# A change to a kernel

A Trainium2 kernel in raw Bass. Each change is traced through the code before it is run; then its result is given, and at the end why.

## The inputs

The reference program's inputs, by name, type and shape:

~~~text
x: float32 [2, 512, 128]
ctx_1024: float32 [2, 154, 128]
fside_Bx16xSxS2_0: float32 [2, 16, 512, 154]
fside_BxSxS2_0: float32 [2, 512, 154]
mask_BxS2_bk0: bool [2, 154]
mask_BxS2_ik0: int32 [2, 154]
g_xattn: float32 [4]
g_ffn: float32 [4]
L0_xattn_Wq: float32 [128, 1024]
L0_xattn_Wk: float32 [128, 1024]
L0_xattn_Wv: float32 [128, 1024]
L0_xattn_Wo: float32 [1024, 128]
L0_xattn_bo: float32 [128]
L0_ffn_router_w: float32 [32, 128]
L0_ffn_expert_weights: float32 [32, 128, 128]
L1_xattn_Wq: float32 [128, 128]
L1_xattn_bq: float32 [128]
L1_xattn_Wk: float32 [128, 128]
L1_xattn_bk: float32 [128]
L1_xattn_Wv: float32 [128, 128]
L1_xattn_bv: float32 [128]
L1_xattn_Wo: float32 [128, 128]
L1_xattn_bo: float32 [128]
L1_ffn_U1: float32 [128, 32]
L1_ffn_V1: float32 [32, 512]
L1_ffn_b1: float32 [512]
L1_ffn_U2: float32 [512, 32]
L1_ffn_V2: float32 [32, 128]
L1_ffn_b2: float32 [128]
L2_xattn_Wq: float32 [128, 128]
L2_xattn_bq: float32 [128]
L2_xattn_Wk: float32 [128, 128]
L2_xattn_bk: float32 [128]
L2_xattn_Wv: float32 [128, 128]
L2_xattn_bv: float32 [128]
L2_xattn_beta_risk: float32 []
L2_xattn_beta_prio: float32 []
L2_xattn_beta_impl: float32 []
L2_ffn_weight: float32 [128, 128]
L2_ffn_bias: float32 [128]
L3_xattn_q_w: float32 [128, 128]
L3_xattn_q_b: float32 [128]
L3_xattn_k_w: float32 [128, 128]
L3_xattn_k_b: float32 [128]
L3_xattn_v_w: float32 [128, 128]
L3_xattn_v_b: float32 [128]
L3_ffn_gate_w: float32 [16, 128]
L3_ffn_expert_bias: float32 [16]
L3_ffn_w1: float32 [16, 64, 128]
L3_ffn_b1: float32 [16, 64]
L3_ffn_w2: float32 [16, 128, 64]
L3_ffn_b2: float32 [16, 128]
L3_ffn_w3: float32 [16, 64, 128]
L3_ffn_b3: float32 [16, 64]
L3_ffn_sw1: float32 [128, 128]
L3_ffn_sb1: float32 [128]
L3_ffn_sw2: float32 [128, 128]
L3_ffn_sb2: float32 [128]
L3_ffn_sw3: float32 [128, 128]
L3_ffn_sb3: float32 [128]
~~~

## The kernel

This version passes the check below. Parts that the changes do not touch are left out, as marked.

~~~python
from contextlib import ExitStack
import concourse.bass as bass
from concourse import mybir
F32 = mybir.dt.float32
BF16 = mybir.dt.bfloat16
I32 = mybir.dt.int32
U32 = mybir.dt.uint32
U16 = mybir.dt.uint16
U8 = mybir.dt.uint8
ALU = mybir.AluOpType
ACT = mybir.ActivationFunctionType
AX = mybir.AxisListType
B, S, D, SK = 2, 512, 128, 154
KM, KR = 128, SK - 128
RR = 4 * KR
KP = 160
TILES = S // 128
# ... lines 18 to 60 stand in the diff
    for part in (stats, turn, project):
        part(0)
    for q in range(HALVES):
# ... lines 64 to 66 left out
        for i, part in enumerate((stats, turn, project)):
# ... lines 68 to 74 left out
def t_uses():
    keys = []
    for h in range(8):
# ... lines 78 to 95 stand in the diff
        keys.append(("ln", q))
    def project(q):
        if kind(q) in ("attn", "attn2") and q >= 2:
            keys.append(("q", q))
        elif kind(q) in ("moe0", "moe3"):
            keys.append(("logits", q))
        elif kind(q) == "lowrank":
# ... lines 103 to 109 stand in the diff
            keys.append(("q1", q))
        elif kind(q) == "attn2" and part == 0:
            keys.extend([("main", q), ("rem", q)])
        elif q == 10 and part == 2:
            keys.extend([("amax_t", q), ("amax_b", q)])
# ... lines 115 to 120 left out
def s_uses():
    keys = []
# ... lines 123 to 126 left out
def build(nc, t, out):
    T_USE = {key: (i % 2, i // 2) for i, key in enumerate(t_uses())}
    S_USE = {key: (i % 2, i // 2) for i, key in enumerate(s_uses())}
    P_KEYS = [(q, n) for q in range(HALVES) for n in range(UNITS[q // 2] if kind(q) == "attn" else
                                                           1 if kind(q) == "attn2" else 0)]
    P_USE = {key: i for i, key in enumerate(P_KEYS)}
# ... lines 133 to 138 stand in the diff
        def sb(name, shape, dt=F32):
            return ctx.enter_context(nc.sbuf_tensor(name, shape, dt))
        def ps(name, cols):
# ... lines 142 to 150 stand in the diff
        x = sb("x", [128, 8, D])
        ctxT = sb("ctxT", [128, B, KP])
# ... lines 153 to 162 left out
        scores_sb = sb("scores_sb", [128, 2, 4, SK])
# ... lines 164 to 166 left out
        mask1_u8 = masks[:, 3, 0:B * SK // 4].bitcast(U8)
        early = sb("early", [128, 4, 8, 128])
        wq0T, wk0, wv0, wo0 = (early[:, i] for i in range(4))
        routerT = sb("routerT", [128, E0])
        experts = sb("experts", [128, E0 * D])
# ... lines 172 to 178 stand in the diff
        u2 = sb("u2", [128, 4, 32])
        v2b = sb("v2b", [33, D])
        gate3T = sb("gate3T", [128, E3])
        b2_exp = sb("b2_exp", [3 * E3, D])
        bias1 = sb("bias1", [128, BR, 16, SK])
        phi = sb("phi", [128, 8, SK])
# ... lines 185 to 191 left out
        vm = {i: keyed[:, 640 * (i - 1):640 * (i - 1) + 1280].rearrange("p (b g c) -> p b g c", b=B, g=4)
              for i in (1, 3)}
        vr = {i: sb(f"vr{i}", [RR, B, 128]) for i in (1, 3)}
# ... lines 195 to 209 left out
        xn = sb("xn", [128, TILES, D])
        stats = sb("stats", [128, TILES, 6])
        meanvar = sb("meanvar", [128, TILES, 2])
        vareps = sb("vareps", [128, TILES])
        rstd = sb("rstd", [128, TILES])
# ... lines 215 to 221 stand in the diff
        spare = sb("spare", [128, 4])
        kT0 = pT[:, 0, 0:10, :].rearrange("p a c -> p (a c)").rearrange("p (h k) -> p h k", h=8)
        vT0 = pT[:, 0, 10:20, :].rearrange("p a c -> p (a c)").rearrange("p (h b k) -> p h b k", h=8, b=B)
        vT0_rem = pT[:, 1, 0:8, 0:B * RR].rearrange("p h (b c) -> p h b c", b=B)
# ... lines 226 to 253 left out
        psS = ps("psS", 2048)
        slot_view = psS[:, :].rearrange("p (s g c) -> p s g c", s=2, g=4)
        psT = [ps("psT0", 512), ps("psT1", 512)]
        psO = ps("psO", 512)
# ... lines 258 to 261 left out
        loaded = {n: sem(f"loaded_{n}") for n in LOADS}
        bias_loaded = [sem(f"bias_loaded{i}") for i in range(8)]
        t_full, t_free = ([sem(f"t_{w}{i}") for i in range(2)] for w in ("full", "free"))
        s_full, s_free = ([sem(f"s_{w}{i}") for i in range(2)] for w in ("full", "free"))
        m_full, m_free, o_full, o_free = (sem(n) for n in ("m_full", "m_free", "o_full", "o_free"))
        dve_done = sem("dve_done")
        pool_done = sem("pool_done")
        zeroed = sem("zeroed")
        consts_ready = sem("consts_ready")
        tanh_ready = sem("tanh_ready")
        eps_added = sem("eps_added")
        rstd_ready = sem("rstd_ready")
        xn_ready = sem("xn_ready")
        xnT_ready = sem("xnT_ready")
        max_ready = sem("max_ready")
        bias_exp_done = sem("bias_exp_done")
        rsum_ready = sem("rsum_ready")
        probs_ready = sem("probs_ready")
        split = sem("split")
        q_stacked = [sem(f"q_stacked{i}") for i in range(4)]
# ... lines 282 to 287 stand in the diff
        acc_first = sem("acc_first")
        mult_ready = sem("mult_ready")
        acc_added = sem("acc_added")
        acc_read = sem("acc_read")
        hidden_ready = sem("hidden_ready")
        q1_ready = sem("q1_ready")
        silu_ready = sem("silu_ready")
        y_done = sem("y_done")
        am_ready = sem("am_ready")
        quant_ready = sem("quant_ready")
        x_final = sem("x_final")
        stored = sem("stored")
        def t_bank(key):
            return psT[T_USE[key][0]]
# ... lines 302 to 305 left out
        def wait_t_full(eng, key):
            i, n = T_USE[key]
            eng.wait_ge(t_full[i], n + 1)
        def wait_t_read(eng, key):
            i, n = T_USE[key]
            eng.wait_ge(t_free[i], n + 1)
# ... lines 312 to 323 left out
        def wait_exp_done(eng, q, n):
            if layer(q) == 1:
                eng.wait_ge(bias_exp_done, BIAS_USE[q, n] + 1)
            elif kind(q) == "attn2":
                eng.wait_ge(exp_out, EXP_OUT[q])
            else:
                wait_s_read(eng, q, n)
# ... lines 331 to 347 left out
        def tile_of(q, n):
            return n // (UNITS[q // 2] // TILES), n % (UNITS[q // 2] // TILES)
        def copy_turned(eng, copy, q, n):
            tt, u = tile_of(q, n)
            nu = UNITS[q // 2] // TILES
            p, cols_of = tt // 2, slice(tt % 2 * 128, tt % 2 * 128 + 128)
            me = "scalar" if eng is nc.scalar else "vector"
            use = O_USE[q, p]
            if turned_by(q, n) == me:
                if use >= 2:
                    eng.wait_ge(o_full, use - 1)
                wait_t_full(eng, ("t", q, n))
                copy(pT[:, use % 2, 4 * u:4 * u + 4, cols_of],
                     t_bank(("t", q, n))[:, :].rearrange("p (g c) -> p g c", g=4)).then_inc(
                    t_free[T_USE["t", q, n][0]], 1)
            if u == nu - 1 and rem_turned_by(q) == me:
                if use >= 2:
                    eng.wait_ge(o_full, use - 1)
                eng.wait_ge(m_full, M_USE[q, tt] + 1)
                copy(pT[0:RR, use % 2, 4 * nu:5 * nu, cols_of],
                     psM[0:RR, 0:128 * nu].rearrange("p (u c) -> p u c", u=nu)).then_inc(m_free, 1)
        block = ctx.enter_context(nc.Block())
        @block.sync
        def _(sp):
            def load(name, dst, src):
                sp.dma_start(dst, src).then_inc(loaded[name], 16)
            load("const", const[:, :], t["const"])
            load("ctxT", ctxT[:, :, :], t["ctxT"])
            load("wk0", wk0[:, :, :], t["wk0"])
            load("wv0", wv0[:, :, :], t["wv0"])
            load("wq0T", wq0T[:, :, :], t["wq0T"])
# ... lines 379 to 385 stand in the diff
                sp.dma_start(bias1[:, i % BR, :, :], src).then_inc(bias_loaded[i], 16)
            for i in range(BR):
                load_bias(i)
            load("phi", phi[:, :, :], t["phi"].rearrange("(t p) k -> p t k", p=128))
# ... lines 390 to 398 left out
            def stack_keys(i):
                save_parts(("k", i), B * SK)
                src = t["parts"][:, :, 0:B * SK].rearrange("(a h d) n k -> h d a n k", h=2, d=8)
                for c, (_, part) in enumerate(PARTS):
                    for h in range(2):
                        r0 = 16 * c + 8 * h
                        sp.dma_start(ks[i][r0:r0 + 8, :, h, :], src[h, :, :, part, :]).then_inc(k_stacked[i], 16)
                sp.dma_start(ks[i][CR - 1:CR, :, :, :].rearrange("p a h k -> p (a h) k"),
                             mask_b[i][0:1, :].unsqueeze(1).broadcast_to([1, 16, B * SK])).then_inc(k_stacked[i], 16)
            def stack_queries(q):
# ... lines 409 to 411 left out
                if q >= 12:
                    wait_s_full(sp, q - 8, UNITS[6] - 1)
                src = t["parts"][:, :, :].rearrange("(a r) n c -> r a n c", r=16)
                for c, (part, _) in enumerate(PARTS):
                    sp.dma_start(qs[q % 2][16 * c:16 * c + 16, :, :], src[:, :, part, :]).then_inc(
# ... lines 417 to 440 left out
        def _(pe):
            mm = nc.tensor.matmul
            def begin_t(key):
                wait_t_free(pe, key)
                return t_bank(key)
            def end_t(ins, key):
                ins.then_inc(t_full[T_USE[key][0]], 1)
            def prepare0():
                pe.wait_ge(loaded["const"], 16)
# ... lines 450 to 457 left out
                for h in range(8):
                    key = ("a0", h)
                    bank = begin_t(key)
                    wait_t_read(pe, ("k0", h))
# ... lines 462 to 497 left out
            def scores(q, n):
# ... lines 499 to 511 left out
            def turn_probs(q, n):
# ... lines 513 to 518 left out
                if u == 0 and M_USE[q, tt] > 0:
                    pe.wait_ge(m_free, M_USE[q, tt])
                p = probs[:, P_USE[q, n] % NP]
                last = nc.tensor.transpose(psM[0:RR, 128 * u:128 * u + 128],
                                           p[:, KM:SK, :].rearrange("p k g -> p (k g)"), ident)
                if u == UNITS[q // 2] // TILES - 1:
                    last.then_inc(m_full, 1)
                bank = begin_t(key)
# ... lines 527 to 559 stand in the diff
                bank = begin_t(key)
                pe.wait_ge(o_free, use + 1)
                for c in range(2):
                    part = oT[:, use % 2, 128 * c:128 * c + 128]
                    o = bank[:, 128 * c:128 * c + 128]
                    if layer(q) == 1:
                        mm(o, part, wo1, start=True, stop=False)
                        last = mm(o, ones[0:1, :], bo1, start=False, stop=True)
# ... lines 568 to 581 stand in the diff
                bank = begin_t(key)
                w = rhs.shape[1]
                for tt in range(TILES):
                    last = mm(bank[:, w * tt:w * tt + w], lhs_of(tt), rhs, start=True, stop=True)
                end_t(last, key)
# ... lines 587 to 615 left out
            def moe3_out(q, n):
                if n == 0:
                    wait_s_read(pe, q, 0)
                    pe.wait_ge(o_free, O_USE[q, 0])
                else:
                    wait_t_read(pe, ("gb", q, n))
                src = h3[:, 0, :] if n == 0 else hg[:, n % 2, :]
                last = mm(psO[:, :], w2T[:, n, :], src, start=n == 0, stop=n == F3N - 1)
                last.then_inc(o_full if n == F3N - 1 else y_done, 1)
            def project(q):
# ... lines 626 to 639 left out
                elif k == "lowrank":
# ... lines 641 to 645 left out
                    end_t(mm(bank[0:32, :], u1[:, :], xnT[b][:, :], start=True, stop=True), key)
            def head(q):
                b, k = q % 2, kind(q)
                if k == "attn":
                    if layer(q) > 0:
# ... lines 651 to 657 stand in the diff
                    expert_unit(q, 0)
                    expert_unit(q, 1)
# ... lines 660 to 676 left out
            def turn(q):
                key = ("ln", q)
                bank = begin_t(key)
                pe.wait_ge(xn_ready, q + 1)
                for tt in range(TILES):
                    last = nc.tensor.transpose(bank[:, 128 * tt:128 * tt + 128], xn[:, tt, :], ident)
                end_t(last, key)
# ... lines 684 to 690 stand in the diff
                        pe.wait_ge(loaded["sq"], 16)
                        pe.wait_ge(loaded["rows"], 16)
# ... lines 693 to 736 left out
                        gate_spread(q, n + 1)
                        moe3_out(q, n)
# ... lines 739 to 745 stand in the diff
                elif k == "attn2":
                    wait_t_read(pe, ("main", q))
                    wait_t_read(pe, ("rem", q))
                    key = ("fin", q)
                    bank = begin_t(key)
# ... lines 751 to 760 left out
                elif k == "moe3":
# ... lines 762 to 764 left out
                    pe.wait_ge(o_free, O_USE[q, 0] + 1)
# ... lines 766 to 772 left out
        def _(dve):
# ... lines 774 to 780 left out
            def link(ins):
                tick(ins)
                settle()
            def copy(dst, src):
                return v.tensor_copy(dst, src)
            def free_t(ins, key):
                ins.then_inc(t_free[T_USE[key][0]], 1)
            def constants():
# ... lines 789 to 803 left out
                v.tensor_scalar(tg_bias[:, :], b_fp8, tg[:, X_SCALE[5]:X_SCALE[5] + 1], None,
                                ALU.mult).then_inc(consts_ready, 1)
                dve.wait_ge(consts_ready, 1)
            def prepare0():
# ... lines 808 to 811 left out
                for h in range(8):
                    key = ("v0", h)
                    wait_t_full(dve, key)
                    src = t_bank(key)[:, 0:B * KP].rearrange("p (b k) -> p b k", b=B)
# ... lines 816 to 827 left out
            def stats_of(q):
# ... lines 829 to 839 left out
                v.tensor_scalar(vareps[:, :], meanvar[:, :, 1], 1e-5, None, ALU.add).then_inc(eps_added, 1)
# ... lines 841 to 847 left out
            def add_to_x(q, key, tiles, width):
# ... lines 849 to 851 left out
                v.scalar_tensor_tensor(xs, t_bank(key)[:, 0:width], tg[:, X_SCALE[s]:X_SCALE[s] + 1], xs,
                                       ALU.mult, ALU.add).then_inc(t_free[T_USE[key][0]], 1)
                wait_t_read(dve, key)
            def maxima(q, n):
                b = q % 2
                ring = P_USE[q, n] % NP
                wait_s_full(dve, q, n)
                src = slot(q, n)[:, :, 0:SK]
                if layer(q) == 1:
                    tt, u = tile_of(q, n)
# ... lines 862 to 891 stand in the diff
                    elif what == "finish":
                        t0 = TILES * (q % 2) + 2 * n
                        add_to_x(q, ("fin", q, n), range(t0, t0 + 2), 256)
            def gating(q):
                first = kind(q) == "moe0"
# ... lines 897 to 949 left out
            def weigh(q, n):
# ... lines 951 to 954 left out
                src = slot(q, n).rearrange("p g (e d) -> p g e d", e=2)
# ... lines 956 to 965 left out
                v.tensor_tensor(dst.rearrange("p (g e d) -> p g e d", g=4, e=2), src, w, ALU.mult).then_inc(done, 1)
            def add_last(q, tt):
# ... lines 968 to 971 left out
                v.tensor_tensor(acc0[:, tile % 2, :], acc0[:, tile % 2, :], mult0[:, m % 2, :],
                                ALU.add).then_inc(acc_added, 1)
            def sum_experts(q, tt):
# ... lines 975 to 977 left out
                v.tensor_reduce(red0[:, :], acc0[:, tile % 2, :].rearrange("p (e d) -> p d e", e=8), AX.X,
                                ALU.add).then_inc(acc_read, 1)
# ... lines 980 to 989 left out
            def project(q):
                k = kind(q)
                if k in ("attn", "attn2") and q >= 2:
                    key = ("q", q)
                    wait_t_full(dve, key)
                    bias, dim = {1: (bq1, 8.0), 2: (bq2, 128.0), 3: (bq3, 8.0)}[layer(q)]
                    free_t(v.tensor_scalar(qT[:, :], t_bank(key)[:, :], bias, dim ** -0.5, ALU.add, ALU.mult), key)
                    if q in STACKS:
# ... lines 998 to 1001 left out
                        link(v.tensor_copy(parts[:, 1, :], left[:, :]))
                        v.tensor_tensor(parts[:, 2, :], left[:, :], parts[:, 1, :],
                                        ALU.subtract).then_inc(split, 1)
                elif k in ("moe0", "moe3"):
                    gating(q)
# ... lines 1007 to 1013 stand in the diff
                    wait_s_full(dve, q, 0)
                    if q == 8:
                        dve.wait_ge(loaded["phi"], 16)
                    sc = scores_sb[:, q % 2, :, :]
                    v.scalar_tensor_tensor(sc, phi[:, TILES * b:TILES * b + TILES, :], coef[:, 1:2],
                                           slot(q, 0)[:, :, 0:SK], ALU.mult, ALU.add).then_inc(
# ... lines 1020 to 1024 left out
            def moe3_hidden(q, n):
                use = (q - 14) * F3N + n
                wait_s_full(dve, q, n)
                dve.wait_ge(silu_ready, use + 1)
# ... lines 1029 to 1034 left out
                v.scalar_tensor_tensor(dst.rearrange("p (g c) -> p g c", g=2), slot(q, n)[:, 2:4, :], b3,
                                       a1[:, use % 2, :].rearrange("p (g c) -> p g c", g=2),
                                       ALU.add, ALU.mult).then_inc(s_free[S_USE[q, n][0]], 1)
# ... lines 1038 to 1044 left out
                elif n == 2 and q == 15:
                    dve.wait_ge(o_full, O_USE[14, 0] + 1)
                free_t(v.tensor_tensor(hg[:, n % 2, :], dst, t_bank(key)[:, :], ALU.mult), key)
# ... lines 1048 to 1054 stand in the diff
                            weigh(q, n)
                        if n % 4 == 0:
# ... lines 1057 to 1063 left out
                elif q == 10 and part == 2:
# ... lines 1065 to 1074 left out
                    v.tensor_scalar(am2[:, 2:4], ident[0:2, 0:2], am2[:, 0:1], None, ALU.mult).then_inc(am_ready, 1)
# ... lines 1076 to 1091 left out
                    for n in (0, *moe3_units(0)) if part == 0 else moe3_units(part):
                        moe3_hidden(q, n)
            def tail(q):
# ... lines 1095 to 1101 stand in the diff
                elif k == "fp8":
                    key = ("fin", q)
                    wait_t_full(dve, key)
                    xs = x[:, half.start:half.stop, :]
                    free_t(v.scalar_tensor_tensor(xs.rearrange("p t d -> p (t d)"), t_bank(key)[:, :], fsc[:, 6:7],
# ... lines 1107 to 1109 left out
                elif k == "moe3":
# ... lines 1111 to 1115 left out
                    v.scalar_tensor_tensor(xs, t_bank(key)[:, :], tg[:, s:s + 1], xs, ALU.mult,
                                           ALU.add).then_inc(x_final, 1)
# ... lines 1118 to 1126 left out
        def _(act):
            a = nc.scalar.activation
            def copy(dst, src):
                return a(dst, src, ACT.Copy)
            def free_t(ins, key):
                ins.then_inc(t_free[T_USE[key][0]], 1)
            def load(name, dst, src):
                act.dma_start(dst, src).then_inc(loaded[name], 16)
# ... lines 1135 to 1185 left out
            def turn(q):
                key = ("ln", q)
                wait_t_full(act, key)
                copy(xnT[q % 2][:, :], t_bank(key)[:, :]).then_inc(xnT_ready, 1)
                act.wait_ge(xnT_ready, q + 1)
                free_t(copy(spare[:, 0:1], t_bank(key)[:, 0:1]), key)
            def exps(q, n):
                ring = P_USE[q, n] % NP
                if P_USE[q, n] >= NP:
                    old = P_KEYS[P_USE[q, n] - NP]
# ... lines 1196 to 1225 stand in the diff
            def gate_exp(q):
                act.wait_ge(exp_in, EXP_IN[q])
                ne = E0 if q < 4 else E3
                a(ex[:, :, 0:ne], lsel[:, :, 0:ne] if q < 4 else lg[:, :, 0:ne], ACT.Exp,
                  scale=1.0 if q < 4 else -1.0).then_inc(exp_out, 1)
            def weigh(q, n):
# ... lines 1232 to 1238 left out
                src = slot(q, n).rearrange("p g c -> p (g c)")
# ... lines 1240 to 1243 left out
            def silu(q, n):
                use = (q - 14) * F3N + n
# ... lines 1246 to 1249 left out
                a(a1[:, use % 2, :].rearrange("p (g c) -> p g c", g=2), slot(q, n)[:, 0:2, :], ACT.Silu,
                  bias=b1).then_inc(silu_ready, 1)
            def project(q):
                if kind(q) in ("moe0", "moe3"):
                    gate_exp(q)
                elif kind(q) == "lowrank":
                    key = ("p1", q)
                    wait_t_full(act, key)
                    free_t(copy(p1, t_bank(key)[0:32, :]), key)
# ... lines 1259 to 1265 stand in the diff
                    weigh(q, 1)
                elif q == 6:
                    a(q1[32:33, :], xnT[0][32:33, :], ACT.Identity, scale=0.0, bias=1.0)
# ... lines 1269 to 1275 stand in the diff
                    a(oT3, psO[:, :], ACT.Identity, bias=sb2).then_inc(o_free, 1)
# ... lines 1277 to 1283 stand in the diff
                        act.wait_ge(zeroed, 2)
                    todo = PREP[3 * part:3 * part + 3] if q == 2 else []
# ... lines 1286 to 1290 left out
                elif k == "lowrank" and part == 0:
                    for n in range(2):
                        wait_s_full(act, q, n)
                        for c in range(2):
                            ins = a(hidden[:, 2 * n + c, :].rearrange("p (g c) -> p g c", g=2),
                                    slot(q, n)[:, 2 * c:2 * c + 2, :], ACT.Gelu_apprx_tanh,
                                    bias=fb1[:, 2 * n + c:2 * n + c + 1])
                            ins.then_inc(hidden_ready, 1)
                        act.wait_ge(hidden_ready, (q - 6) * 4 + 2 * n + 2)
                        copy(spare[:, 2:3], slot(q, n)[:, 0, 0:1]).then_inc(s_free[S_USE[q, n][0]], 1)
# ... lines 1301 to 1319 left out
        def _(pool):
# ... lines 1321 to 1325 left out
            def link(ins):
                chain[0] += 1
                ins.then_inc(pool_done, 1)
                pool.wait_ge(pool_done, chain[0])
            def split_keys(i):
# ... lines 1331 to 1333 left out
                rem = left[:, 0:n]
                link(g.tensor_copy(parts[:, 0, 0:n], rem))
                link(g.tensor_tensor(rem, rem, parts[:, 0, 0:n], ALU.subtract))
                link(g.tensor_copy(parts[:, 1, 0:n], rem))
                g.tensor_tensor(parts[:, 2, 0:n], rem, parts[:, 1, 0:n], ALU.subtract).then_inc(split, 1)
            def normalise(q, n):
                i = P_USE[q, n]
                pool.wait_ge(rsum_ready, P_READY.get(q, i + 1))
# ... lines 1342 to 1349 stand in the diff
                pool.wait_ge(eps_added, q + 1)
                g.tensor_tensor(rstd[:, :], vareps[:, :], expo[:, :], ALU.pow).then_inc(rstd_ready, 1)
            def add_quarters(q, first, last):
                for n in range(first, last):
# ... lines 1354 to 1362 left out
                    g.tensor_tensor(acc0[:, tile % 2, :], acc0[:, tile % 2, :], mult0[:, m % 2, :],
                                    ALU.add).then_inc(acc_added, 1)
# ... lines 1365 to 1381 stand in the diff
                        for b in range(B):
                            g.memset(qs[b][96:128, :, :], 1.0).then_inc(ones_set, 1)
                            pool.wait_ge(ones_set, b + 1)
                elif kind(q) == "moe0":
                    if q == 2 and part == 0:
                        pool.wait_ge(o_full, O_USE[1, 1] + 1)
                        g.memset(vm[1][:, :, :, :], 0.0)
                        g.memset(ks[3][:, :, :, :], 0.0)
                        g.memset(vm[3][:, :, :, :], 0.0).then_inc(zeroed, 1)
# ... lines 1391 to 1397 left out
def kernel(**inputs):
# ... lines 1399 to 1404 left out
    ctx_pad = np.zeros((128, B, KP), np.float32)
    ctx_pad[:, :, :SK] = i["ctx_1024"].transpose(2, 0, 1)
    const = np.concatenate([
# ... lines 1408 to 1415 stand in the diff
    def hidden_major(w, shared):
        both = np.concatenate([shared[None], w.reshape(E3 // 2, 128, 128)])
        return both.transpose(2, 0, 1)
    arrays = {
        "const": const, "pair_sel": pair_sel, "ctxT": ctx_pad,
# ... lines 1421 to 1449 left out
        "b2_exp": np.tile(i["L3_ffn_b2"], (3, 1)),
# ... lines 1451 to 1455 left out
    t["parts"] = nc.dram_tensor("parts_scratch", (128, 3, HT), BF16, kind="Internal").ap()
# ... lines 1457 to 1460 left out
~~~

## The check

Each version is built for the chip and then run in the instruction-level simulator with its race detector on. The run must end, and the outputs must be finite and agree with the reference within bounds. A version can fail by a data race, a semaphore race, a deadlock, NaN or inf, wrong values, a read of memory that it has not written, or a refusal by the build. The simulator fills memory that was never written with NaN and refuses most reads of bytes that still belong to an earlier tile. The race detector takes semaphore waits and drains, with what follows from them, as order. Queue order serves between TensorE's matmuls and transposes, except in the row-tile case below; on another engine it does not order a compute instruction's write after an earlier compute instruction's read, whatever the distance. It also counts as data races, when nothing orders them, two engines on one PSUM bank and 32-partition quadrant, reads included; two matmuls from different row tiles of one tiling mode into one bank and quadrant; and two Pool instructions in which different Q7 cores both read or both write the same 16 partitions, the cores being counted from each operand's start partition. A wait on an engine's compute instruction covers its earlier compute instructions. Most reads of SBUF or PSUM bytes last written under another tensor's name are refused, padding included.

## Change 1, to the kernel above

~~~diff
--- before.py
+++ after.py
@@ -18,43 +18,62 @@
 HALVES = 16
 HT = S
 BR = 3
-NP = 6
+NP = 5
 E0, E3 = 32, 16
 F3N = 1 + E3 // 2
+NB = 2
 NEG = -1.0e30
 KINDS = ["attn", "moe0", "attn", "lowrank", "attn2", "fp8", "attn", "moe3"]
 UNITS = {0: 8, 2: 16, 6: 16}
-LAGS = {0: 3, 2: 2, 6: 2}
+LAGS = {0: (3, 3, 4, 6), 2: (2, 3, 6, 8), 6: (2, 3, 6, 8)}
 PARTS = [(0, 0), (0, 1), (1, 0), (1, 1), (0, 2), (2, 0), (1, 2)]
 CR = 16 * len(PARTS) + 1
 def kind(q):
     return KINDS[q // 2]
 def layer(q):
     return q // 4
-def steps(q, first, last):
-    n_units, lag = UNITS[q // 2], LAGS[q // 2]
-    pair0 = n_units // 2 - 1
+def steps(s, first, last):
+    n, (lag, v_first, v_last, end) = UNITS[s], LAGS[s]
     for k in range(first, last):
-        if k < n_units:
-            yield "scores", k
-        if q // 2 == 0 and 2 <= k <= n_units + 1:
-            yield "normalise", k - 2
-        if k >= lag:
-            yield "transpose", k - lag
-        if k == pair0 + 5:
-            yield "values", 0
-        if k == pair0 + 7:
-            yield "finish", 0
-    if last == n_units + lag:
-        yield "values", 1
-        yield "finish", 1
+        if k < 2 * n:
+            yield "scores", *unit(s, k)
+        if s == 0 and 2 <= k < 2 * n + 2:
+            yield "normalise", *unit(s, k - 2)
+        if lag <= k < 2 * n + lag:
+            yield "transpose", *unit(s, k - lag)
+        for pair in range(4):
+            since = k - ((pair + 1) * n // 2 - 1)
+            q, p = 2 * s + pair // 2, pair % 2
+            if s > 0 and since == 2:
+                yield "sums", q, p
+            if s > 0 and since == 3:
+                yield "turn sums", q, p
+            if s > 0 and since == 4:
+                yield "expand", q, p
+            if v_first <= since <= v_last:
+                yield "values", q, (p, since - v_first)
+            if since == v_last:
+                yield "evacuate", q, p
+            if since == end:
+                yield "finish", q, p
+def unit(s, k):
+    return 2 * s + k // UNITS[s], k % UNITS[s]
+def tail_end(s):
+    return UNITS[s] + LAGS[s][3]
 def head_steps(q):
-    return steps(q, 0, 2)
+    k0 = q % 2 * UNITS[q // 2]
+    return steps(q // 2, k0, k0 + 2)
 def rest_steps(q, part):
-    d = 2 if layer(q) == 0 else 3
-    return steps(q, 2 + part * d, 2 + part * d + d if part < 2 else UNITS[q // 2])
+    s, n = q // 2, UNITS[q // 2]
+    if q % 2 == 0:
+        cuts = (2, n // 2 - 3, n // 2, n)
+    else:
+        first = tail_end(s)
+        cuts = (first, min(first + 3, 2 * n), min(first + 5, 2 * n), 2 * n)
+    return steps(s, cuts[part], cuts[part + 1])
 def tail_steps(q):
-    return steps(q, UNITS[q // 2], UNITS[q // 2] + LAGS[q // 2])
+    s, n = q // 2, UNITS[q // 2]
+    return steps(s, n + 2, tail_end(s)) if q % 2 == 0 else steps(s, 2 * n, n + tail_end(s))
 def rest_units(part):
     return (range(2, 5), range(5, 8), range(8, 16))[part]
 def walk(head, tail, stats, turn, project, rest):
@@ -78,18 +97,22 @@
         keys += [("k0", h), ("v0", h)]
     keys += [("a0", h) for h in range(8)]
     keys += [("vo", b, i) for b in range(B) for i in range(2)] + [("vr", b) for b in range(B)]
-    def of_steps(q, events):
-        for what, n in events:
+    def of_steps(events):
+        for what, q, n in events:
             if what == "transpose":
                 keys.append(("t", q, n))
+            if what == "turn sums":
+                keys.append(("rt", q, n))
+            if what == "expand":
+                keys.append(("rx", q, n))
             if what == "finish":
                 keys.append(("fin", q, n))
     def head(q):
         if kind(q) == "attn":
-            of_steps(q, head_steps(q))
+            of_steps(head_steps(q))
     def tail(q):
         if kind(q) == "attn":
-            of_steps(q, tail_steps(q))
+            of_steps(tail_steps(q))
         elif kind(q) != "moe0":
             keys.append(("fin", q))
     def turn(q):
@@ -103,7 +126,7 @@
             keys.append(("p1", q))
     def rest(q, part):
         if kind(q) == "attn":
-            of_steps(q, rest_steps(q, part))
+            of_steps(rest_steps(q, part))
         elif q == 2:
             keys.extend(PREP[3 * part:3 * part + 3])
         elif kind(q) == "lowrank" and part == 0:
@@ -133,6 +156,7 @@
     M_USE = {key: i for i, key in enumerate((q, tt) for q in range(HALVES) if kind(q) == "attn" for tt in range(TILES))}
     O_KEYS = [(q, p) for q in range(HALVES) if kind(q) == "attn" for p in range(2)] + [(q, 0) for q in (14, 15)]
     O_USE = {key: i for i, key in enumerate(O_KEYS)}
+    PAIR_USE = {key: i for i, key in enumerate((q, p) for q in (4, 5, 12, 13) for p in range(2))}
     P_READY = {8: 17, 9: 18}
     BIAS_USE = {key: i for i, key in enumerate((q, n) for q in (4, 5) for n in range(16))}
     with ExitStack() as ctx:
@@ -142,9 +166,8 @@
             return ctx.enter_context(nc.psum_tensor(name, [128, cols], F32))
         def sem(name):
             return ctx.enter_context(nc.semaphore(name))
-        const = sb("const", [128, 616])
-        head_ones = const[:, 456:584].rearrange("p (g c) -> p g c", g=4)
-        rem_ones = const[:, 584:616]
+        const = sb("const", [128, 584])
+        head_sel = const[0:16, 456:584]
         rmask = const[:, 452:456]
         ident, dmask, iota32, iota16, ones = (const[:, 0:128], const[:, 128:132], const[:, 132:260],
                                               const[:, 260:324], const[:, 324:452])
@@ -172,7 +195,7 @@
         w_exp0 = experts[:, :].rearrange("p (e d) -> p e d", e=E0)
         w1T, w3T, w2T = (experts[:, 1152 * i:1152 * i + 1152].rearrange("p (n c) -> p n c", n=F3N) for i in range(3))
         gT = experts[0:3 * E3, 3456:3456 + HT]
-        sq = sb("sq", [128, 12, D])
+        sq = sb("sq", [128, 11, D])
         wq1, wk1, wv1, wo1, wq2, wk2, wv2, w_fp8, wq3, wk3, wv3 = (sq[:, i, :] for i in range(11))
         u1 = sb("u1", [128, 32])
         v1 = sb("v1", [32, 512])
@@ -215,7 +238,10 @@
         probs = sb("probs", [128, NP, SK, 4])
         negmax = sb("negmax", [128, NP, 4])
         sums = sb("sums", [128, NP, 4])
-        rexp = sb("rexp", [128, 256])
+        pair_sums = sb("pair_sums", [128, 2, 2, 16])
+        pair_rsums = sb("pair_rsums", [128, 2, 2, 16])
+        rT = sb("rT", [16, 256])
+        rexp = sb("rexp", [128, 2, 256])
         rsums = sb("rsums", [128, NP, 4])
         pT = sb("pT", [128, 2, 20, 256])
         oT = sb("oT", [128, 2, 256])
@@ -282,6 +308,8 @@
         k_stacked = {i: sem(f"k_stacked{i}") for i in (1, 3)}
         ones_set = sem("ones_set")
         parts_saved = sem("parts_saved")
+        sums_ready = sem("sums_ready")
+        rexp_ready = sem("rexp_ready")
         exp_in = sem("exp_in")
         exp_out = sem("exp_out")
         gate_ready = sem("gate_ready")
@@ -379,7 +407,7 @@
             load("wo0", wo0[:, :, :], t["wo0"])
             load("routerT", routerT[:, :], t["routerT"])
             load("w_exp0", w_exp0[:, :, :], t["w_exp0"])
-            load("sq", sq[:, 0:11, :], t["sq"])
+            load("sq", sq[:, :, :], t["sq"])
             def load_bias(i):
                 b, tt = i // TILES, i % TILES
                 src = t["fside4"][b, :, 128 * tt:128 * tt + 128, :].rearrange("h p k -> p h k")
@@ -527,33 +555,48 @@
                 for g in range(4):
                     last = nc.tensor.transpose(bank[:, 128 * g:128 * g + 128], p[:, 0:KM, g], ident)
                 end_t(last, key)
-            def values(q, p):
+            def values(q, p, piece):
                 b, i, nu = q % 2, layer(q), UNITS[q // 2] // TILES
                 use = O_USE[q, p]
-                for n in range(p * 2 * nu, (p + 1) * 2 * nu):
-                    if n >= (p + 1) * 2 * nu - 4:
-                        wait_t_read(pe, ("t", q, n))
-                pe.wait_ge(m_free, M_USE[q, 2 * p + 1] + 1)
-                if use > 0:
-                    pe.wait_ge(o_free, use)
+                pieces = LAGS[q // 2][2] - LAGS[q // 2][1] + 1
+                if piece == 0:
+                    for n in range(p * 2 * nu, (p + 1) * 2 * nu):
+                        if n >= (p + 1) * 2 * nu - 4:
+                            wait_t_read(pe, ("t", q, n))
+                    if use > 0:
+                        pe.wait_ge(o_free, use)
                 src = pT[:, use % 2]
                 if i == 0:
-                    for c in range(8):
+                    for c in range(4 * piece, 4 * piece + 4):
                         mm(psO[:, 0:256], vo_main[:, b, c, :], src[:, c, :], start=c == 0, stop=False)
-                    for u in range(2):
+                else:
+                    g = piece
+                    for u in range(nu):
+                        mm(psO[32 * u:32 * u + 32, 0:256], vm[i][:, b, u, 32 * g:32 * g + 32],
+                           src[:, 4 * u + g, :], start=g == 0, stop=False, skip_group_check=True)
+                if piece < pieces - 1:
+                    return
+                pe.wait_ge(m_free, M_USE[q, 2 * p + 1] + 1)
+                for u in range(nu):
+                    if i == 0:
                         last = mm(psO[:, 0:256], vo_rem[0:RR, b, u, :], src[0:RR, 8 + u, :], start=False, stop=u == 1)
-                else:
-                    for c, main, rem in ((0, vm[i][:, b], vr[i][:, b]), (256, None, None)):
-                        for g in range(4):
-                            for u in range(nu):
-                                w = head_ones[:, g, :] if main is None else main[:, u, 32 * g:32 * g + 32]
-                                mm(psO[32 * u:32 * u + 32, c:c + 256], w, src[:, 4 * u + g, :],
-                                   start=g == 0, stop=False, skip_group_check=True)
-                        for u in range(nu):
-                            w = rem_ones[0:RR, :] if rem is None else rem[:, 32 * u:32 * u + 32]
-                            last = mm(psO[32 * u:32 * u + 32, c:c + 256], w, src[0:RR, 4 * nu + u, :],
-                                      start=False, stop=True, skip_group_check=True)
+                    else:
+                        last = mm(psO[32 * u:32 * u + 32, 0:256], vr[i][:, b, 32 * u:32 * u + 32],
+                                  src[0:RR, 4 * nu + u, :], start=False, stop=True, skip_group_check=True)
                 last.then_inc(o_full, 1)
+            def turn_sums(q, p):
+                key = ("rt", q, p)
+                bank = begin_t(key)
+                pe.wait_ge(sums_ready, PAIR_USE[q, p] + 1)
+                for c in range(2):
+                    last = nc.tensor.transpose(bank[0:16, 128 * c:128 * c + 128],
+                                               pair_rsums[:, O_USE[q, p] % 2, c, :], ident)
+                end_t(last, key)
+            def expand(q, p):
+                wait_t_read(pe, ("rt", q, p))
+                key = ("rx", q, p)
+                bank = begin_t(key)
+                end_t(mm(bank[:, 0:256], head_sel, rT[:, :], start=True, stop=True), key)
             def finish(q, p):
                 key = ("fin", q, p)
                 use = O_USE[q, p]
@@ -568,14 +611,18 @@
                     else:
                         last = nc.tensor.transpose(o, part, ident)
                 end_t(last, key)
-            def run_steps(q, events):
-                for what, n in events:
+            def run_steps(events):
+                for what, q, n in events:
                     if what == "scores":
                         scores(q, n)
                     elif what == "transpose":
                         turn_probs(q, n)
+                    elif what == "turn sums":
+                        turn_sums(q, n)
+                    elif what == "expand":
+                        expand(q, n)
                     elif what == "values":
-                        values(q, n)
+                        values(q, *n)
                     elif what == "finish":
                         finish(q, n)
             def tokens_major(key, lhs_of, rhs):
@@ -651,7 +698,7 @@
                         wait_stacked(pe, q)
                     if layer(q) > 0 and b == 0:
                         wait_stacked(pe, ("k", layer(q)))
-                    run_steps(q, head_steps(q))
+                    run_steps(head_steps(q))
                 elif k == "moe0":
                     if q == 2:
                         pe.wait_ge(loaded["w_exp0"], 16)
@@ -684,7 +731,7 @@
             def rest(q, part):
                 k = kind(q)
                 if k == "attn":
-                    run_steps(q, rest_steps(q, part))
+                    run_steps(rest_steps(q, part))
                 elif k == "moe0":
                     todo = PREP[3 * part:3 * part + 3] if q == 2 else []
                     if q == 2 and part == 0:
@@ -739,7 +786,7 @@
             def tail(q):
                 b, k = q % 2, kind(q)
                 if k == "attn":
-                    run_steps(q, tail_steps(q))
+                    run_steps(tail_steps(q))
                 elif k == "lowrank":
                     wait_t_read(pe, ("q1", q))
                     tokens_major(("fin", q), lambda tt: q1[:, 128 * tt:128 * tt + 128], v2b[:, :])
@@ -862,30 +909,37 @@
                     if u == 0:
                         dve.wait_ge(bias_loaded[TILES * b + tt], 16)
                     use = BIAS_USE[q, n]
-                    if use >= 2:
-                        dve.wait_ge(bias_exp_done, use - 1)
+                    if use >= NB:
+                        dve.wait_ge(bias_exp_done, use - NB + 1)
                     part = bias1[:, (TILES * b + tt) % BR, 4 * u:4 * u + 4, :]
-                    v.tensor_tensor(scores_sb[:, use % 2, :, :], src, part, ALU.add).then_inc(
+                    v.tensor_tensor(scores_sb[:, use % NB, :, :], src, part, ALU.add).then_inc(
                         s_free[S_USE[q, n][0]], 1)
-                    src = scores_sb[:, use % 2, :, :]
+                    src = scores_sb[:, use % NB, :, :]
                     wait_s_read(dve, q, n)
                 v.tensor_reduce(negmax[:, ring, :], src, AX.X, ALU.max, negate=True).then_inc(max_ready, 1)
             def reciprocals(q, n):
                 ring = P_USE[q, n] % NP
                 wait_exp_done(dve, q, n)
                 v.reciprocal(rsums[:, ring, :], sums[:, ring, :]).then_inc(rsum_ready, 1)
+            def pair_reciprocals(q, p):
+                nu = UNITS[q // 2] // TILES
+                wait_exp_done(dve, q, (p + 1) * 2 * nu - 1)
+                use = O_USE[q, p]
+                v.reciprocal(pair_rsums[:, use % 2], pair_sums[:, use % 2]).then_inc(sums_ready, 1)
             def scale_values(q, p):
                 use = O_USE[q, p]
                 dve.wait_ge(o_full, use + 1)
-                link(v.reciprocal(rexp[:, :], psO[:, 256:512]))
-                v.tensor_tensor(oT[:, use % 2, :], psO[:, 0:256], rexp[:, :], ALU.mult).then_inc(o_free, 1)
-            def run_steps(q, events):
-                for what, n in events:
+                dve.wait_ge(rexp_ready, PAIR_USE[q, p] + 1)
+                v.tensor_tensor(oT[:, use % 2, :], psO[:, 0:256], rexp[:, use % 2, :], ALU.mult).then_inc(o_free, 1)
+            def run_steps(events):
+                for what, q, n in events:
                     if what == "scores":
                         maxima(q, n)
                     elif what == "normalise":
                         reciprocals(q, n)
-                    elif what == "values" and layer(q) > 0:
+                    elif what == "sums":
+                        pair_reciprocals(q, n)
+                    elif what == "evacuate" and layer(q) > 0:
                         scale_values(q, n)
                     elif what == "transpose":
                         copy_turned(nc.vector, copy, q, n)
@@ -1007,7 +1061,7 @@
             def head(q):
                 b, k = q % 2, kind(q)
                 if k == "attn":
-                    run_steps(q, head_steps(q))
+                    run_steps(head_steps(q))
                 elif k == "moe0":
                     weigh(q, 0)
                 elif k == "attn2":
@@ -1048,7 +1102,7 @@
             def rest(q, part):
                 b, k = q % 2, kind(q)
                 if k == "attn":
-                    run_steps(q, rest_steps(q, part))
+                    run_steps(rest_steps(q, part))
                 elif k == "moe0":
                     for n in rest_units(part):
                         if n % 4 != 1:
@@ -1095,7 +1149,7 @@
                 b, k = q % 2, kind(q)
                 half = range(TILES * b, TILES * b + TILES)
                 if k == "attn":
-                    run_steps(q, tail_steps(q))
+                    run_steps(tail_steps(q))
                 elif k == "moe0":
                     add_last(q, TILES - 1)
                     sum_experts(q, TILES - 1)
@@ -1196,30 +1250,42 @@
                     wait_t_full(act, ("t", *old) if kind(old[0]) == "attn" else ("rem", old[0]))
                 act.wait_ge(max_ready, P_USE[q, n] + 1)
                 if layer(q) == 1:
-                    src = scores_sb[:, BIAS_USE[q, n] % 2, :, :]
+                    src = scores_sb[:, BIAS_USE[q, n] % NB, :, :]
                 elif kind(q) == "attn2":
                     src = scores_sb[:, q % 2, :, :]
                 else:
                     src = slot(q, n)
+                if kind(q) == "attn" and layer(q) > 0:
+                    tt, u = tile_of(q, n)
+                    totals = pair_sums[:, O_USE[q, tt // 2] % 2, tt % 2, 4 * u:4 * u + 4]
+                else:
+                    totals = sums[:, ring, :]
                 for g in range(4):
-                    if kind(q) == "attn" and layer(q) > 0:
-                        last = a(probs[:, ring, :, g], src[:, g, 0:SK], ACT.Exp, bias=negmax[:, ring, g:g + 1])
-                    else:
-                        last = a(probs[:, ring, :, g], src[:, g, 0:SK], ACT.Exp, bias=negmax[:, ring, g:g + 1],
-                                 accum_out=sums[:, ring, g:g + 1])
+                    last = a(probs[:, ring, :, g], src[:, g, 0:SK], ACT.Exp, bias=negmax[:, ring, g:g + 1],
+                             accum_out=totals[:, g:g + 1])
                 if layer(q) == 1:
                     last.then_inc(bias_exp_done, 1)
                 elif kind(q) == "attn2":
                     last.then_inc(exp_out, 1)
                 else:
                     last.then_inc(s_free[S_USE[q, n][0]], 1)
-            def run_steps(q, events):
-                for what, n in events:
+            def run_steps(events):
+                for what, q, n in events:
                     if what == "scores":
                         exps(q, n)
                     elif what == "transpose":
                         copy_turned(nc.scalar, copy, q, n)
-                    elif what == "values" and layer(q) == 0:
+                    elif what == "turn sums":
+                        key = ("rt", q, n)
+                        wait_t_full(act, key)
+                        free_t(copy(rT[:, :], t_bank(key)[0:16, 0:256]), key)
+                    elif what == "expand":
+                        key = ("rx", q, n)
+                        wait_t_full(act, key)
+                        copy(rexp[:, O_USE[q, n] % 2, :], t_bank(key)[:, 0:256]).then_inc(rexp_ready, 1)
+                        act.wait_ge(rexp_ready, PAIR_USE[q, n] + 1)
+                        free_t(copy(spare[:, 3:4], t_bank(key)[:, 0:1]), key)
+                    elif what == "evacuate" and layer(q) == 0:
                         use = O_USE[q, n]
                         act.wait_ge(o_full, use + 1)
                         a(oT[:, use % 2, :], psO[:, 0:256], ACT.Identity, bias=bo0).then_inc(o_free, 1)
@@ -1259,7 +1325,7 @@
             def head(q):
                 k = kind(q)
                 if k == "attn":
-                    run_steps(q, head_steps(q))
+                    run_steps(head_steps(q))
                 elif k == "attn2":
                     exps(q, 0)
                 elif k == "moe0":
@@ -1269,7 +1335,7 @@
             def tail(q):
                 k = kind(q)
                 if k == "attn":
-                    run_steps(q, tail_steps(q))
+                    run_steps(tail_steps(q))
                 elif k == "moe3":
                     silu(q, F3N - 1)
                     act.wait_ge(o_full, O_USE[q, 0] + 1)
@@ -1277,7 +1343,7 @@
             def rest(q, part):
                 k = kind(q)
                 if k == "attn":
-                    run_steps(q, rest_steps(q, part))
+                    run_steps(rest_steps(q, part))
                 elif k == "moe0":
                     if q == 2 and part == 0:
                         act.wait_ge(consts_ready, 1)
@@ -1342,8 +1408,8 @@
                 p = probs[:, i % NP, :, :]
                 g.tensor_tensor(p, p, rsums[:, i % NP, :].unsqueeze(1).broadcast_to([128, SK, 4]),
                                 ALU.mult).then_inc(probs_ready, 1)
-            def run_steps(q, events):
-                for what, n in events:
+            def run_steps(events):
+                for what, q, n in events:
                     if what == "normalise":
                         normalise(q, n)
             def stats_of(q):
@@ -1365,17 +1431,17 @@
             def head(q):
                 k = kind(q)
                 if k == "attn":
-                    run_steps(q, head_steps(q))
+                    run_steps(head_steps(q))
                 elif k == "attn2":
                     normalise(q, 0)
                 elif k == "moe0":
                     add_quarters(q, 0, 2)
             def tail(q):
                 if kind(q) == "attn":
-                    run_steps(q, tail_steps(q))
+                    run_steps(tail_steps(q))
             def rest(q, part):
                 if kind(q) == "attn":
-                    run_steps(q, rest_steps(q, part))
+                    run_steps(rest_steps(q, part))
                     if q == 1 and part == 2:
                         wait_t_full(pool, ("vr", 1))
                         pool.wait_ge(probs_ready, P_USE[1, 5] + 1)
@@ -1408,8 +1474,7 @@
         np.eye(128), (np.arange(128)[:, None] % 32 // 8 == np.arange(4)[None, :]),
         np.tile(np.arange(E0), (128, TILES)), np.tile(np.arange(E3), (128, TILES)), np.ones((128, 128)),
         np.arange(128)[:, None] % 4 == np.arange(4)[None, :],
-        np.tile(np.arange(128) // 32 == np.arange(128) % 32 // 8, (128, 1)),
-        np.arange(128)[:, None] % 4 == np.arange(32)[None, :] // 8],
+        np.arange(128)[:, None] == np.arange(128)[None, :] // 8],
         axis=1).astype(np.float32)
     pair_sel = ((np.arange(3 * E3)[:, None, None] % E3 == 2 * np.arange(E3 // 2)[None, :, None]
                  + np.arange(128)[None, None, :] // 64) * 0x3F80).astype(np.uint16)
~~~

### Trace

1. The diff in order.
- Constants: `NP` 6→5, `NB = 2`, `LAGS` tuples. `steps` runs over a stage s with both halves in one index k.
- `t_uses`: new keys "rt" and "rx", with events now carrying q.
- `PAIR_USE` is added. `const` shrinks 616→584 columns, with `head_sel = const[0:16, 456:584]`; `sq` shrinks 12→11.
- New buffers: `pair_sums`, `pair_rsums` [128,2,2,16], `rT` [16,256]; `rexp` widens to [128,2,256]. New semaphores: `sums_ready`, `rexp_ready`.
- PE: `values` in pieces, `turn_sums`, `expand`.
- DVE: `pair_reciprocals`, and `scale_values` waits on `rexp_ready`.
- ACT: `accum_out` into `pair_sums`, copies to `rT` and `rexp`, and a spare copy into `spare[:, 3:4]`.
- Host: the constant columns.

2. Constant widths. 128+4+192 ends at 324, ones ends at 452, rmask at 456, and the new block at 584. iota32 is 128 wide (E0·4) and iota16 is 64, so the host list adds to 128+4+128+64+128+4+128 = 584. `head_sel[r, m] = (r == m // 8)` for r<16. It closes.

3. Step coverage, s=0 (n=8, LAGS 3,3,4,6). `tail_end(0)` = 14. head(0): 0..1. rest(0): cuts (2,1,4,8). Part 0 is `steps(0, 2, 1)`, an empty range, but part 1 is then `steps(0, 1, 4)`, since cuts[1] = n//2−3 = 1 and cuts[2] = 4. So k=1 is issued twice, in head and in rest part 1. Does `n // 2 - 3` really give 1 for n=8? Yes: 8//2 = 4, minus 3 = 1. Head covers k=0,1, part 0 covers none, and part 1 covers 1,2,3. The event ("scores", 0, 1) therefore occurs twice in stage 0, provided `walk` calls rest(0, part) with part 1. `rest_steps` is called with part 0..2 by the enumeration in `walk`.

4. What the duplicate does on each engine. For k=1 and s=0: scores yes; normalise needs k≥2; transpose needs k≥3; no pair event, since pair 0 has since = 1−3 = −2. So the only extra event is scores(0,1), on PE, DVE (maxima) and ACT (exps). `s_uses` has its body left out; `S_USE` is a dict from enumerate, so if keys are listed once the counts are off, and if listed twice the last index wins for both. `P_KEYS` comes from `UNITS` and has each unit once.

5. Counts after the duplicate. DVE's maxima increments `max_ready` once per call, while ACT waits `act.wait_ge(max_ready, P_USE[q, n] + 1)`. After the repeat, `max_ready` runs one ahead of `P_USE`, so exps(0,2) waits for 3, which DVE meets after the second maxima(0,1). exps(0,2) could then read `negmax[:, 2, :]` before the maxima of unit 2 has written it. S slots: unit (0,1) sits in bank set 1. Its uses are numbered i//2; PE's scores waits for `s_free` by S_USE and increments `s_full` at the end. The second scores(0,1) repeats wait values already met, so PE may write the slot again while earlier reads are pending.

6. Does the walk really use part 1 for q=0? Line 60 onward prints `for i, part in enumerate((stats, turn, project))`, with the enumeration loop over halves; the lines after are left out, but rest takes part 0, 1, 2 for attn ("q == 1 and part == 2", "d if part < 2" in the old code). Before the change the cuts were 2, 4, 6, 8 for layer 0, contiguous. All three parts are thus run for each q.

7. The other stages for comparison. n=16: cuts (2, 5, 8, 16), contiguous. For q odd, s=0: first = 14, cuts (14, min(17,16)=16, 16, 16); head(1): 8,9; tail(0): `steps(0, 10, 14)`; tail(1): `steps(0, 16, 22)`. These are contiguous, and pair 3 has its end at 15+6 = 21, covered. s=1: tail_end = 24, tail(4): 18..23, rest(5): 24,27,29,32, tail(5): 32..39; pair 3 ends at 31+8 = 39. Only s=0 and q=0 repeats a step.

8. Sequence on the T banks for s=0: k=1 has no T event, so the T counts stay right.

9. Race or hang first? Suppose scores(0,1) increments `s_full[1]` each time. If `s_uses` filters on "scores" events (it is not printed), the key list would have (0,0),(0,1),(0,1),(0,2)…, giving S_USE (0,1) → index 2, set 0, use 1, and (0,0) → set 0, use 0. Both calls on (0,1) then use set 0 with number 1, and set 1 gets (0,2) at index 3, use 1, which waits `s_free[1]` ≥ 1 if `wait_s_free` is like `wait_t_free`. Nothing frees set 1 for use 0, so PE waits for ever at scores(0,2). The first scores(0,1) waits `s_free[0]` ≥ 1, given by exps(0,0), and passes.

10. If `s_uses` instead lists each unit once, (0,1) is set 1, use 0 for both calls. The first scores(0,1) needs no free and the second also waits for 0, so PE rewrites PSUM while DVE or ACT reads it: a data race. Which holds? `s_uses` has a short body, `def s_uses(): keys = []` with four lines left out at 123 to 126. The diff leaves lines 123 to 126 unchanged, although `steps` changed both its signature and the shape of its events. A body unpacking step events would have needed an edit, as `of_steps` did. The likely reading is that keys are listed by unit, once each, so step 10's case is the stronger. In that case every semaphore count runs ahead, so nothing hangs at once.

11. The remaining new places. `turn_sums` gives [16,128] per c into `bank[0:16, ...]`; ACT copies it to `rT` and frees the bank; `expand` waits for that read, K=16 from partition 0 on both operands. The `rexp` ring: the write for use+2 needs the oT multiply of use to be over. In s=1 the expand of pair p+2 follows exps whose scores maxima DVE issued after the evacuation of pair p (since 6 there, against since 4 + 16 steps here), and ACT waits on those `max_ready` counts. `pair_sums` closes in the same way. `values`: `start=g == 0` clears per 32-row quadrant; psO rows 32u, one u per quadrant, so the pieces keep their sums. `wait_t_read` on the transposes at piece 0, since 3 against lag 2, is issued after them. These close.

12. Weighing. The repeated k=1 at q=0 comes from printed arithmetic alone: `head_steps(0)` gives 0,1 and `rest_steps(0, 1)` gives 1,2,3. Its consequence is a second PE write of unit (0,1)'s PSUM slot with a free-wait already met, while DVE's reduce and ACT's exponentials read that slot, and `max_ready` then one ahead. That is expected to surface as a data race in the first layer; a deadlock stays possible if the unseen key list follows the events.

Verdict before the run: it fails with a data race (chance of passing: 4 in 100).

### Result

The version failed with a data race.

~~~text
PsumBankConflict: PSUM bank conflict (core 0): DVE READ(psS) and the earlier Activation READ(psS) both use PSUM bank 2, partitions 0-31, and nothing orders them: the earlier instruction is Activation instruction #31 and engine DVE is only synchronized with Activation instructions through #24.
Prior Instruction I-3611 : ACT Activation out=[dt.float32@probs_set+617:[[3080, 128], [4, 154]], dt.float32@sums_set+5:[[20, 128], [1, 1]]] in=[dt.float32@psS_set+1280:[[2048, 128], [1, 154]], dt.float32@negmax_set+5:[[20, 128], [1, 1]], 1, 0] func=ActivationFunctionType.Exp 
Current Instruction I-2208 : DVE TensorReduce wait:S[s_full1]>=1 out=[dt.float32@negmax_set+4:[[20, 128], [1, 4]]] in=[dt.float32@psS_set+1024:[[2048, 128], [256, 4], [1, 154]]] op=AluOpType.max axis=AxisListType.X negate=True  update:S[max_ready]++1
~~~

## Trying a fix

Steps 3 and 10 found the fault: the DVE reduce at `psS` 1024, still waiting for `s_full1` at 1, repeats unit (0,1) against that unit's ACT `Exp` at 1280. The first cut must not fall below 2, where `head_steps` stops.

~~~diff
--- before.py
+++ after.py
@@ -67,5 +67,5 @@
     s, n = q // 2, UNITS[q // 2]
     if q % 2 == 0:
-        cuts = (2, n // 2 - 3, n // 2, n)
+        cuts = (2, max(2, n // 2 - 3), n // 2, n)
     else:
         first = tail_end(s)
~~~

For n = 8 the cuts become 2, 2, 4, 8, so part 0 is empty and each step from 0 to 21 of stage 0 occurs once; n = 16 keeps 2, 5, 8, 16. PE, DVE, ACT, Pool and `t_uses` take the same generator, so with each step once the counts stay matched. The first race ended the run early, so the new `rT`, `rexp` and `pair_sums` paths are still untested; their printed waits close, which leaves the left-out lines as the main risk. Chance of passing: 85 in 100.

The patched version passed the check.

The run confirms that the repeated step was the only fault the check meets; the patched version was not run on a chip. The patch cures it: the second `maxima(0, 1)` is gone and no wait was added. Part 0 of q = 0 stays empty, as it already was under change 1. "The first cut" is loose: `cuts[0]` was already 2, and the bound is on `cuts[1]`. The repeated reduce carries the wait for `s_full1` at 1, but it is not held there: the first scores had already met that wait.

## Why change 1 failed

The rule comes from the check: two engines on one PSUM bank and 32-partition quadrant need an order, reads included. Before the change `rest_steps` began at `2 + part * d`, so no step was issued twice, and likely the slot's free stood between ACT's reads and the next DVE read. The Trainium skill's page on PSUM says that ScalarE and VectorE reads overlapping there raise `PSUM_COLLISION` and mostly return wrong data, so on a chip the kernel can compute wrong values when the two overlap in time (not run).

The trace in hindsight. Step 3 decided it. Steps 7 and 11 mislabel the stage as "s=1"; q = 4, 5 gives q // 2 = 2, though their numbers (24, 32 to 39, 16 steps from pair p to pair p+2) recount correctly. Steps 9 and 10 rested on the left-out body of `s_uses`; the wait on `s_full1` confirms set 1, use 0, so step 10's case holds and step 9's hang does not arise. Step 10 overstates that "every semaphore count runs ahead": the extra event adds only to the counts of scores, maxima and exps (`s_full[1]`, `max_ready`, `s_free[1]`), and the T counts stay right, as step 8 says. Step 6 inferred the three parts from partly omitted lines. Steps 10 and 12 stressed the PE rewrite of the slot; the pair reported is the DVE reduce against the ACT exp, and the run reported no PE write. The patched version removes that write too.

To carry over. When a schedule's step ranges are rewritten as formulas of a unit count, evaluate the cuts for every unit count in use, and check that head, rest and tail ranges meet without overlap: a repeated step can meet semaphore counts that are already reached.
